# A change to a kernel

A Trainium2 kernel in raw Bass. Each change is traced through the code before it is run; then its result is given, and at the end why.

## The inputs

From the reference program:

~~~python
kernel_name = 'mk_adaln_ffn_d2_seqx_r8_23f270'
~~~

The reference program's inputs, by name, type and shape:

~~~text
x: float32 [2, 512, 128]
cond_1024: float32 [2, 128]
mask_Bx1x1xS_ff0: float32 [2, 1, 1, 512]
L0_cond_c_attn_w: float32 [128, 384]
L0_cond_c_attn_b: float32 [384]
L0_cond_c_proj_w: float32 [128, 128]
L0_cond_c_proj_b: float32 [128]
L0_cond_uk_w: float32 [128, 128]
L0_cond_uk_b: float32 [128]
L0_cond_uv_w: float32 [128, 128]
L0_cond_uv_b: float32 [128]
L0_ffn_expert_tokens: float32 [8, 128]
L0_ffn_W1: float32 [8, 128, 512]
L0_ffn_b1: float32 [8, 512]
L0_ffn_W2: float32 [8, 512, 512]
L0_ffn_b2: float32 [8, 512]
L0_ffn_W3: float32 [8, 512, 128]
L0_ffn_b3: float32 [8, 128]
L1_cond_weight: float32 [1, 128, 128, 1]
L1_ffn_gate_w: float32 [128, 8]
L1_ffn_c_fc: float32 [8, 128, 512]
L1_ffn_fc_bias: float32 [8, 1, 512]
L1_ffn_c_proj: float32 [8, 512, 128]
L1_ffn_proj_bias: float32 [8, 1, 128]
~~~

## The kernel

This version passes the check below. Parts that the changes do not touch are left out, as marked.

~~~python
from contextlib import ExitStack
import concourse.bass as bass
from concourse import mybir
ALU = mybir.AluOpType
ACT = mybir.ActivationFunctionType
F32 = mybir.dt.float32
BF16 = mybir.dt.bfloat16
F16 = mybir.dt.float16
I32 = mybir.dt.int32
U32 = mybir.dt.uint32
AX_X = mybir.AxisListType.X
P = 128
B, S, D = 2, 512, 128
R = S // P
# ... lines 15 to 18 left out
E = 8
HID = 512
HC = HID // P
# ... lines 22 to 31 left out
NB = (2 * B * S + E * (P - 1)) // P
CAP = int(1.25 * B * S * 2 / E)
CT = -(-CAP // P)
# ... lines 35 to 44 left out
LEAD, UNROLL = 3, 4
LOOPS = (NB - LEAD - 4) // UNROLL
REST = LEAD + LOOPS * UNROLL
# ... lines 48 to 63 left out
def build(nc, x, cond, mask, attn_w, attn_b, proj_w, proj_b, uk_w, uk_b, uv_w, uv_b,
          et, W1, b1, W2, b2, W3, b3, l1w, gate_w, c_fc, fc_b, c_proj, pr_b, out):
    ctx = ExitStack()
    with ctx:
# ... lines 68 to 74 left out
        x0_d = dram("x0_slots", (E * SLOTS0, 2 * D + 2), F16)
        x1_d = dram("x1_slots", (DUMP1 + P, D + 1), F32)
        y0_d = dram("y0_rows", (FREE1, D), F32)
        y1_d = dram("y1_rows", (FREE1 + E * CT * P, D), F32)
        def sb(name, shape, dt=F32, stack=ctx):
            return stack.enter_context(nc.sbuf_tensor(name, shape, dt))
        w2_sb = [[sb(f"w2_sb{k}{q}", [P, E * HID], F16) for q in range(2)] for k in range(HC)]
        zeros = w2_sb[HC - 1][0]
        w1_sb = [[sb(f"w1_sb{m}{q}", [P, E * P], F16) for q in range(2)] for m in range(HC)]
        w_ring = [sb(f"w_ring{n}", [P, E, P]) for n in range(W_RING)]
        x_sb = sb("x_sb", [P, B, R, D])
        sent = sb("sent", [P, B, 2, R, D + 1])
        ident = sb("ident", [P, P])
        identh = sb("identh", [P, P], F16)
# ... lines 89 to 93 left out
        gate_sb = sb("gate_sb", [P, E])
        wc_sb = sb("wc_sb", [P, B, P])
        wcT_sb = sb("wcT_sb", [P, B, P])
        iota_e = sb("iota_e", [P, R, E])
        base0 = sb("base0", [P, E])
# ... lines 99 to 104 stand in the diff
        is_free = sb("is_free", [P, CT])
        top_v = sb("top_v", [P, B, R, 8])
        top_i = sb("top_i", [P, B, R, 8], U32)
        top_f = sb("top_f", [P, B, R, 8])
        oh = sb("oh", [P, 2, B, R, E])
        ohsum = sb("ohsum", [P, B, R, E])
        cnt = sb("cnt", [P, 2, B, E])
        cntb = sb("cntb", [P, 2, B, E], BF16)
        rank = sb("rank", [P, 2, B, R, E])
        pick = sb("pick", [P, 2, B, R, E])
        slot_f = sb("slot_f", [P, 2, B, R])
        rank_f = sb("rank_f", [P, 2, B, R])
        keep = sb("keep", [P, 2, B, R])
        slot0 = sb("slot0", [P, 2, B, R], I32)
        slot1 = sb("slot1", [P, 2, B, R], I32)
# ... lines 120 to 177 left out
        b3_sb = sb("b3_sb", [P, E * D])
        fc_sb = sb("fc_sb", [P, E, HID])
        cp_sb = sb("cp_sb", [P, E, HC, D])
        prb_sb = sb("prb_sb", [P, E, D])
        back = sb("back", [P, 2, B, R, D])
# ... lines 183 to 185 left out
        xcT = sb("xcT", [P, B, R, P])
# ... lines 187 to 200 left out
        (x_in, rows_in, wqkv_in, uk_in, cond_in, mask_in, misc_in, b3_in, w_hi, w_lo, l1w_in,
         zero_out) = sems(
            "x_in rows_in wqkv_in uk_in cond_in mask_in misc_in b3_in w_hi w_lo l1w_in "
            "zero_out")
        w_in = [sem(f"w_in{n}") for n in range(W_RING)]
        pool_step, dve_step, act_step, ident_ready, consts, zeroed = sems(
            "pool_step dve_step act_step ident_ready consts zeroed")
# ... lines 208 to 215 left out
        a_done, a_used, m_parts, s_done, exp_done, pv_done, o_ready, cnt_ready, slot_ready, tab_ready = sems(
            "a_done a_used m_parts s_done exp_done pv_done o_ready cnt_ready slot_ready tab_ready")
        qka_in = [sem(f"qka_in{n}") for n in range(2)]
        qkb_in = [sem(f"qkb_in{n}") for n in range(2)]
        sent0, tx_done, xgT_ready, mm1_done, gelu1_done, h1_ready, mm2_done, gelu2_done, h2_ready, \
            mm3_done, y_ready = sems(
                "sent0 tx_done xgT_ready mm1_done gelu1_done h1_ready mm2_done gelu2_done h2_ready "
                "mm3_done y_ready")
        hi1_ready, hi2_ready, z_copied, tz_done = sems("hi1_ready hi2_ready z_copied tz_done")
# ... lines 225 to 233 stand in the diff
        tg_in = [sem(f"tg_in{n}") for n in range(2)]
        z_out = [sem(f"z_out{n}") for n in range(2)]
        back1_in = [sem(f"back1_in{n}") for n in range(B)]
        def stepper(eng, stepped):
            steps = 0
            def step(ins):
                nonlocal steps
                steps += 1
                ins.then_inc(stepped, 1)
                eng.wait_ge(stepped, steps)
# ... lines 244 to 254 left out
        def b_pieces():
            out = [[] for _ in range(groups + 1)]
            for c in range(groups * KC + 1):
                n, kc = divmod(c, KC)
# ... lines 259 to 261 left out
                if c:
                    out[n] += [("pv", *divmod(c - 1, KC))]
            out[groups - 1] += out.pop()
            return out
        def tail(b):
            out = [("on", b, 0), ("on", b, 1), ("onT", b, 0), ("on", b, 2), ("onT", b, 1), ("on", b, 3),
                   ("onT", b, 2), ("onT", b, 3)]
            return out + [("aT", b), ("route", b), ("a", b), ("count", b)]
        def merged(one, two):
            at = sorted([((i + 0.5) / len(one), 0, p) for i, p in enumerate(one)]
                        + [((i + 0.5) / len(two), 1, p) for i, p in enumerate(two)], key=lambda q: q[:2])
# ... lines 273 to 275 left out
        for n in range(groups + LAG):
            first = a_pieces(n) if n < groups + 1 else []
            if n == groups - 1:
                first = first + tail(0)
            schedule += merged(first, by_group[n - LAG] if n >= LAG else [])
        schedule += tail(1) + [("total",)]
        a_order = [p for p in schedule if p[0] not in ("s", "pv")]
        a_at = {p: i for i, p in enumerate(a_order)}
        pair = [ctx.enter_context(nc.psum_tensor(f"pair{n}", [P, 2, 512], F32)) for n in range(2)]
# ... lines 285 to 290 stand in the diff
            return n * (NU + 1) + k
        def p_index(n, k):
            return n * NU + k - 1
        def chunk_of(w):
            n, k = divmod(w, NU)
# ... lines 296 to 300 left out
        def table(eng, row, first, n):
            _, values = nc.values_load_multi_w_load_instructions(
                tab[0:1, row, bass.ds(first, n)], engines=[eng], min_val=0,
                max_val=(E - 1) if row == 0 else E * SLOTS0 - P,
                skip_runtime_bounds_check_because="the table's values are clamped when it is made")
            return values
        def w_tile(n):
            cols_of = lambda c: slice(c * P, (c + 1) * P)
            by_expert = lambda t, at: t[:, :].rearrange("p (e n) -> p e n", e=E)[:, :, at]
            if n < HC * HC:
                k, m = divmod(n, HC)
# ... lines 312 to 320 left out
        def _(sp):
            sp.dma_start(x_sb[:, :, :, :], x.rearrange("b (p r) d -> p b r d", r=R)).then_inc(x_in, 16)
            for at_row, n, src in (
# ... lines 324 to 332 left out
                sp.dma_start(rows_sb[at_row:at_row + n, :], src).then_inc(rows_in, 16)
            def store_parts(b):
                for i in range(2):
                    n = 2 * b + i
                    sp.wait_ge(parts_ready, n + 1)
# ... lines 338 to 342 left out
            sp.wait_ge(consts, 1)
# ... lines 344 to 350 left out
            sp.wait_ge(mask_ready, 1)
# ... lines 352 to 356 left out
            def rows_stored(b):
                sp.wait_ge(rows_out[2 * b], 16 * len(Q_PART))
                sp.wait_ge(rows_out[2 * b + 1], 16 * len(K_PART))
                sp.wait_ge(krest_out[b], 16 * 6)
            def load_a(n):
                b, g = divmod(n, NG)
                if n >= 2:
                    sp.wait_ge(a_done, a_at[("score", n - 2, KC - 1, G // 2 - 1)] + 1)
                sp.dma_start(qa[:, n % 2], q_rows_d[b][:, g * G:(g + 1) * G, :]).then_inc(qka_in[n % 2], 16)
                sp.dma_start(ka[:, n % 2], k_rows_d[b][0:MAX_ROW, g * G:(g + 1) * G, :]
                             ).then_inc(qka_in[n % 2], 16)
            def load_b(n):
                b, g = divmod(n, NG)
                if n >= 2:
                    sp.wait_ge(s_done, s_index(n - 1, 0))
                sp.dma_start(qb[0:MAX_ROW, n % 2], q_rows_d[b][:, g * G:(g + 1) * G, :]
                             ).then_inc(qkb_in[n % 2], 16)
                sp.dma_start(kb[:, n % 2], k_rows_d[b][:, g * G:(g + 1) * G, :]).then_inc(qkb_in[n % 2], 16)
                sp.wait_ge(a_used, a_at[("maxT", n)] + 1)
                for m in range(3):
                    sp.dma_start(qb[MAX_ROW + m:MAX_ROW + m + 1, n % 2], mrow[m * G:(m + 1) * G, n % 2, :]
# ... lines 378 to 384 left out
            sp.wait_ge(a_done, 1)
            sp.wait_ge(a_used, 1)
# ... lines 387 to 390 left out
            def load_block(j, c, first):
                i, s, _ = block_of(j, c)
                if later(i, 2):
                    sp.wait_ge(xgT_ready, i - 1)
                sp.dma_start(xg[:, s], x0_d[bass.ds(first, P), :]
                             ).then_inc(xg_in[s], 16)
            def collect(src, signals):
                by_token = src[1:FREE1].rearrange("(k b p r) d -> k b p r d", k=2, b=B, r=R)
# ... lines 399 to 404 stand in the diff
            first = table(mybir.EngineType.SP, 1, 0, LEAD)
            for i in range(LEAD):
                load_block(0, i, first[i])
            with sp.Fori(0, LOOPS) as j:
                first = table(mybir.EngineType.SP, 1, UNROLL * j + LEAD, UNROLL)
                for n in range(UNROLL):
                    load_block(j, LEAD + n, first[n])
            first = table(mybir.EngineType.SP, 1, REST, NB - REST)
            for i in range(REST, NB):
                load_block(0, i, first[i - REST])
            for s in range(2):
                sp.wait_ge(y_out[s], 16 * ((NB - s + 1) // 2))
            collect(y0_d, back_in)
            def load_expert(e):
                if e >= 2:
                    sp.wait_ge(tgT_ready, e - 1)
                whole = e * CAP + (CT - 1) * P
                sp.dma_start(tg[:, e % 2, 0:CT - 1], x1_d[e * CAP:whole, :]
                             .rearrange("(c p) d -> p c d", p=P)).then_inc(tg_in[e % 2], 16)
                sp.dma_start(tg[0:LAST, e % 2, CT - 1], x1_d[whole:whole + LAST, :]
                             ).then_inc(tg_in[e % 2], 16)
            sp.wait_ge(sent1, 16 * B * R * 2)
            for e in range(E):
                load_expert(e)
            for s in range(2):
                sp.wait_ge(z_out[s], 16 * CT * (E // 2))
            collect(y1_d, back1_in)
            for b in range(B):
                sp.wait_ge(r_ready, R * (b + 1))
                sp.dma_start(out[b].rearrange("(p r) d -> p r d", r=R), x_sb[:, b]).then_inc(out_sent, 16)
            sp.wait_ge(out_sent, 16 * B)
        @block.gpsimd
        def _(pool):
            step = stepper(pool, pool_step)
            step(pool.memset(ident[:, :], 0.0))
            pool.affine_select(out=ident[:, :], in_=ident[:, :], compare_op=ALU.not_equal, fill=1.0, base=0,
                               pattern=[[-1, P]], channel_multiplier=1).then_inc(ident_ready, 1)
            for t, v in ((identb, 0.0), (identh, 0.0), (causal_a, 0.0), (causal_b, 0.0), (tri, 1.0),
                         (onesb, 1.0), (hmask, 1.0)):
                last = pool.memset(t[:, :], v)
# ... lines 445 to 474 left out
            for b in range(B):
                for k in range(2):
                    pool.iota(sent[:, b, k].bitcast(I32)[:, :, D], [[1, R]], base=1 + (k * B + b) * S,
                              channel_multiplier=R)
            pool.iota(free_row[:, :, :], [[CT * P, E], [P, CT]], base=FREE1, channel_multiplier=1, **any_f)
            pool.iota(dump[:, :], [[0, 1]], base=DUMP1, channel_multiplier=1, **any_f).then_inc(consts, 1)
# ... lines 481 to 489 left out
            x0_clear = x0_d.rearrange("(n p w) c -> n p w c", p=P, w=CLEAR_ROWS)
            x1_clear = x1_d[0:DUMP1].rearrange("(p w) d -> p w d", p=P)
            y1_clear = y1_d[1:FREE1].rearrange("(p w) d -> p w d", p=P)
            def zero_rows(n, width):
                return zeros[:, 0:width].rearrange("p (o c) -> p o c", o=1).broadcast_to([P, n, width])
            clears = [(x0_clear[n], zero_rows(CLEAR_ROWS, 2 * D + 2)) for n in range(N_CLEAR - 2)]
            clears += [(x1_clear, zero_rows(DUMP1 // P, 2 * D + 2).bitcast(F32)),
                       (y1_clear, zero_rows(2 * B * S // P, 2 * D).bitcast(F32))]
            for n in range(W_TILES - W_RING):
# ... lines 499 to 534 stand in the diff
                    k = P if c < CT - 1 else LAST
                    pool.indirect_dma_start(
                        y1_d, bass.IndirectOffsetOnAxis(ap=id1[0:k, e % 4, c:c + 1], axis=0),
                        z_sb[0:k, e % 2, c, :], None).then_inc(z_out[e % 2], 16)
        @block.scalar
        def _(act):
# ... lines 541 to 543 left out
            act.dma_start(vb_bc[:, :], attn_b[2 * D:3 * D].partition_broadcast(P)).then_inc(misc_in, 16)
            act.dma_start(lw_sb, l1w.rearrange("a o i c -> (a o) (i c)")).then_inc(cond_in, 16)
            for b in range(B):
                act.dma_start(cond_bc[:, b, :], cond[b].partition_broadcast(P)).then_inc(cond_in, 16)
            act.dma_start(mask_sb[:, :], mask.rearrange("b i j s -> (b i j) s")).then_inc(mask_in, 16)
            act.dma_start(proj_sb[:, :], proj_w).then_inc(misc_in, 16)
            act.dma_start(projb_bc[:, :], proj_b.partition_broadcast(P)).then_inc(misc_in, 16)
            act.dma_start(gate_sb[:, :], gate_w).then_inc(misc_in, 16)
            act.wait_ge(var_ready, 1)
            act.activation(nrm[:, :, 2], nrm[:, :, 1], ACT.Sqrt).then_inc(sqrt_ready, 1)
            for n in range(2 * B):
                b, i = divmod(n, 2)
# ... lines 556 to 558 left out
                act.copy(part[:, n, 0, 0:w], src).then_inc(hi_ready, 1)
                act.wait_ge(mid_ready, n + 1)
                act.copy(part[:, n, 1, 0:w], res[:, i, 0:w]).then_inc(act_step, 1)
            def high_part(n):
                act.wait_ge(w_in[n % W_RING], 16 * (n // W_RING + 1))
                if n == (HC - 1) * HC:
# ... lines 565 to 570 stand in the diff
                    continue
                _, n, k = piece
                v = s_index(n, k)
                if v in high_at:
                    high_part(high_at.index(v))
                act.wait_ge(s_done, v + 1)
                if k == 0:
                    if n >= 2:
                        act.wait_ge(pv_done, (n - 2) * KC + 1)
                    act.activation(pimg[:, n % 2, :], bank(4 + v % 3), ACT.Exp).then_inc(exp_done, 1)
# ... lines 581 to 586 left out
                act.activation(p_ring[:, w % P_RING, 0:width], bank(4 + v % 3)[:, 0:width], ACT.Exp
                               ).then_inc(exp_done, 1)
            act.wait_ge(pv_done, groups * KC)
            act.wait_ge(a_done, a_at[("on", B - 1, R - 1)] + 1)
            for n in range(W_EARLY, W_TILES):
                high_part(n)
            def hidden_units(i, e, got, to, bias_row, done):
                for c in range(HC):
                    ins = act.activation(to[:, c * P:(c + 1) * P], got[:, c * P:(c + 1) * P], ACT.Gelu,
                                         bias=cols[:, bass.ds(e * HC + (bias_row + c), 1)], scale=DOWN)
# ... lines 597 to 602 left out
                hidden_units(i, e, bank(1 + s), h32[:, 0], ROW_B1, gelu1_done)
            def gelu2(j, c, e):
                i, s, _ = block_of(j, c)
                act.wait_ge(tz_done, i + 1)
# ... lines 607 to 612 stand in the diff
            gelu1(0, 0, of[0])
            gelu1(0, 1, of[1])
            for i in range(LEAD):
# ... lines 616 to 621 left out
                    gelu2(j, LEAD + n, of[n])
            of = table(mybir.EngineType.Activation, 0, REST, NB - REST)
            for i in range(REST, NB):
# ... lines 625 to 630 stand in the diff
                for c in range(HC):
                    act.wait_ge(fc_done, e * HC + c + 1)
                    if e >= 2 and c == 0:
                        act.wait_ge(z_done, e - 1)
                    act.activation(hT[:, e % 2, c, :], bank(2 + c % 2)[:, 0:CAP], ACT.Gelu,
# ... lines 636 to 638 left out
        def _(pe):
            mm, tr = pe.matmul, pe.transpose
            pe.wait_ge(ident_ready, 1)
            pe.wait_ge(x_in, 16)
            for b in range(B):
                for r in range(R):
                    ins = tr(bank(b)[:, r * P:(r + 1) * P], x_sb[:, b, r, :], ident[:, :])
# ... lines 646 to 648 left out
            tr(bank(2)[:, 0:N_ROWS], rows_sb[0:N_ROWS, :], ident[0:N_ROWS, 0:N_ROWS])
            tr(bank(2)[:, P:2 * P], uk_sb, ident[:, :])
            tr(bank(2)[:, 2 * P:3 * P], uv_sb, ident[:, :]).then_inc(cols_done, 1)
            pe.wait_ge(xT_ready, 1)
            pe.wait_ge(wqkv_in, 16)
            mm(bank(4), wqkv[:, 0:D], xT[:, 0, :], start=True, stop=True).then_inc(qkv_done, 1)
            mm(bank(5), wqkv[:, D:2 * D], xT[:, 0, :], start=True, stop=True).then_inc(qkv_done, 1)
# ... lines 656 to 660 left out
            mm(bank(6), wqkv[:, 0:D], xT[:, 1, :], start=True, stop=True).then_inc(qkv_done, 1)
            mm(bank(7), wqkv[:, D:2 * D], xT[:, 1, :], start=True, stop=True).then_inc(qkv_done, 1)
# ... lines 663 to 693 left out
            def score(n, t, hp):
# ... lines 695 to 697 left out
                for i in range(2):
                    j = 2 * hp + i
                    to = a_bank(("score", n, t, hp))[:, i, :]
# ... lines 701 to 704 left out
            def second_scores(n, k):
                v = s_index(n, k)
                to = bank(4 + v % 3)
# ... lines 708 to 742 left out
            for piece in schedule:
# ... lines 744 to 750 left out
                if a_at[piece] >= 2:
                    pe.wait_ge(a_used, a_at[piece] - 1)
                to = a_bank(piece)[:, 0, :]
                if kind == "score":
                    ins = score(*arg)
                elif kind == "maxT":
                    pe.wait_ge(m_parts, arg[0] + 1)
                    to = to.bitcast(BF16)
# ... lines 759 to 766 left out
                elif kind == "onT":
                    b, r = arg
                    pe.wait_ge(a_used, a_at[("on", b, r)] + 1)
                    ins = tr(to[:, 0:P], on_sb[:, r % 2].rearrange("p h d -> p (h d)"), ident[:, :])
                elif kind == "aT":
                    b, = arg
                    pe.wait_ge(misc_in, 64)
                    pe.wait_ge(a_used, a_at[("onT", b, R - 1)] + 1)
# ... lines 775 to 780 left out
                elif kind == "route":
                    b, = arg
                    pe.wait_ge(a_used, a_at[("aT", b)] + 1)
# ... lines 784 to 795 left out
                ins.then_inc(a_done, 1)
            def transpose_x(j, c):
# ... lines 798 to 801 left out
                to = bank(0).bitcast(F16)
# ... lines 803 to 845 left out
            pe.wait_ge(a_used, len(a_order))
# ... lines 847 to 871 left out
            for i in range(REST, NB):
                second_layer(0, i, of[i + 1 - REST])
                if i + 2 < NB:
                    first_layer(0, i + 2, of[i + 3 - REST])
                if i + 3 < NB:
                    transpose_x(0, i + 3)
# ... lines 878 to 906 stand in the diff
                    pe.wait_ge(tgT_ready, e - 1)
                for c in range(CT):
                    k = P if c < CT - 1 else LAST
                    ins = tr(bank(e % 2)[:, c * P:c * P + k], tg[0:k, e % 2, c, 0:D], ident[0:k, 0:k])
                ins.then_inc(tt_done, 1)
            def hidden(e):
                pe.wait_ge(tgT_ready, e + 1)
                for c in range(HC):
# ... lines 915 to 917 left out
                    mm(bank(2 + c % 2)[:, 0:CAP], fc_sb[:, e, c * P:(c + 1) * P], tgT[:, e % 2, :],
                       start=True, stop=True).then_inc(fc_done, 1)
            def project(e):
# ... lines 921 to 923 left out
                for t in range(CT):
                    k = P if t < CT - 1 else LAST
                    for c in range(HC):
# ... lines 927 to 933 stand in the diff
            for e in range(E):
                if e + 1 < E:
                    hidden(e + 1)
# ... lines 937 to 940 left out
        def _(dve):
            step = stepper(dve, dve_step)
            tt, ts, copy = dve.tensor_tensor, dve.tensor_scalar, dve.tensor_copy
# ... lines 944 to 946 left out
            for b in range(B):
                step(dve.scalar_tensor_tensor(out=wc_sb[:, b, :], in0=lw_sb, scalar=float(D) ** -0.5,
                                              in1=cond_bc[:, b, :], op0=ALU.mult, op1=ALU.mult))
                step(dve.tensor_tensor_reduce(out=sq_sb, in0=wc_sb[:, b, :], in1=wc_sb[:, b, :], scale=1.0,
                                              scalar=0.0, op0=ALU.mult, op1=ALU.add,
                                              accum_out=nrm[:, b, 0:1]))
            ts(nrm[:, :, 1], nrm[:, :, 0], 1e-8, None, ALU.add).then_inc(var_ready, 1)
            dve.wait_ge(mask_in, 16)
            step(copy(mpart[:, 0, :], mask_sb[:, :]))
            step(tt(mres[:, :], mask_sb[:, :], mpart[:, 0, :], ALU.subtract))
            step(copy(mpart[:, 1, :], mres[:, :]))
            tt(mpart[:, 2, :], mres[:, :], mpart[:, 1, :], ALU.subtract).then_inc(mask_ready, 1)
# ... lines 959 to 965 left out
            copy(uvT, bank(2)[:, 2 * P:3 * P]).then_inc(cols_ready, 1)
# ... lines 967 to 976 left out
            def residue(n):
# ... lines 978 to 981 left out
                tt(res[:, i, 0:w], src, part[:, n, 0, 0:w], ALU.subtract).then_inc(mid_ready, 1)
# ... lines 983 to 1001 left out
            ts(vplace, place, vimg[:, 0:1], None, ALU.mult).then_inc(vplace_ready, 1)
# ... lines 1003 to 1005 left out
            for b in range(B):
                dve.wait_ge(v_done, b + 1)
                tt(v_sb[:, b, :, :, 0:HD], bank(b).rearrange("p (k h d) -> p k h d", k=KC, h=H),
                   vb_bc[:, :].rearrange("p (o h d) -> p o h d", o=1, h=H).broadcast_to([P, KC, H, HD]),
                   ALU.add).then_inc(v_ready, 1)
# ... lines 1011 to 1013 left out
            ts(vplace, place, vimg[:, 1:2], None, ALU.mult).then_inc(vplace_ready, 1)
# ... lines 1015 to 1034 left out
            copy(wcT_sb[:, :, :].rearrange("p b i -> p (b i)"), bank(3)[:, 0:B * P]).then_inc(wcT_ready, 1)
            dve.wait_ge(simg_ready, 1)
            def low_part(n):
                dve.wait_ge(w_hi, n + 1)
                _, (hi, lo) = w_tile(n)
                dve.scalar_tensor_tensor(out=lo, in0=w_ring[n % W_RING][:, :, :], scalar=W_UP, in1=hi,
                                         op0=ALU.mult, op1=ALU.subtract).then_inc(w_lo, 1)
            def maxima(n, first, last):
                b, g = divmod(n, NG)
                mine = slice(g * G, (g + 1) * G)
                if first == 0:
                    dve.wait_ge(a_used, a_at[("score", n, KC - 1, G // 2 - 1)] + 1)
                    if n:
                        dve.wait_ge(a_done, a_at[("maxT", n - 1)] + 1)
                for at_step in range(first, last):
# ... lines 1050 to 1059 left out
                    else:
                        tt(mp[:, :, 2, :], mr[:, :, :], mp[:, :, 1, :], ALU.subtract).then_inc(m_parts, 1)
# ... lines 1062 to 1073 left out
            for piece in schedule:
# ... lines 1075 to 1079 left out
                if kind == "pv":
                    n, kc = arg
                    if kc == KC - 1:
                        dve.wait_ge(pv_done, (n + 1) * KC)
                        if n >= O_RING:
                            dve.wait_ge(a_done, a_at[("on", (n - O_RING) // NG, R - 1)] + 1)
                        copy(o_sb[:, n % O_RING, :], bank(7)).then_inc(o_ready, 1)
                    continue
                dve.wait_ge(a_done, a_at[piece] + 1)
                got = a_bank(piece)
                flat = got[:, 0, :]
                if kind == "score":
                    n, t, hp = arg
                    b, g = divmod(n, NG)
                    dve.tensor_reduce(mA[:, b, t, g * G + 2 * hp:g * G + 2 * hp + 2],
                                      got[:, :, 0:(t + 1) * P], AX_X, ALU.max).then_inc(a_used, 1)
# ... lines 1096 to 1099 left out
                elif kind == "maxT":
# ... lines 1101 to 1103 left out
                    copy(mrow[:, n % 2, :], flat.bitcast(BF16)[0:3 * G, 0:S]).then_inc(a_used, 1)
                elif kind == "on":
                    b, r = arg
                    view = flat.rearrange("p (h c) -> p h c", c=32)
                    dve.wait_ge(a_used, a_at[piece])
                    step(dve.reciprocal(rden[:, :], view[:, :, HD]))
                    tt(on_sb[:, r % 2], view[:, :, 0:HD],
                       rden[:, :].rearrange("p (h o) -> p h o", o=1).broadcast_to([P, H, HD]), ALU.mult
                       ).then_inc(a_used, 1)
                elif kind == "onT":
                    b, r = arg
                    copy(onT[:, r, :], flat[:, 0:P]).then_inc(a_used, 1)
                elif kind == "aT":
                    b, = arg
                    ts(aT[:, :, :].rearrange("p r q -> p (r q)"), flat, cols[:, ROW_PROJ:ROW_PROJ + 1], None,
                       ALU.add).then_inc(a_used, 1)
                elif kind == "a":
                    b, = arg
                    tt(a_sb[:, :, :], flat.rearrange("p (r d) -> p r d", r=R),
                       projb_bc[:, :].rearrange("p (o d) -> p o d", o=1).broadcast_to([P, R, D]), ALU.add
                       ).then_inc(a_used, 1)
                    dve.wait_ge(a_used, a_at[piece] + 1)
# ... lines 1126 to 1130 left out
                elif kind == "route":
                    b, = arg
                    copy(lg[:, b].rearrange("p r e -> p (r e)"), flat[:, 0:R * E]).then_inc(a_used, 1)
                    dve.wait_ge(a_used, a_at[piece] + 1)
# ... lines 1135 to 1138 left out
                    copy(cntb[:, 0, b, :], cnt[:, 0, b, :]).then_inc(cnt_ready, 1)
                elif kind == "count":
                    b, = arg
                    tt(rank[:, 0, b, 0, :], flat[:, 0:E], base0[:, :], ALU.add).then_inc(a_used, 1)
                    dve.wait_ge(a_used, a_at[piece] + 1)
# ... lines 1144 to 1149 left out
                    copy(slot0[:, :, b, :], slot_f[:, :, b, :]).then_inc(slot_ready, 1)
                else:
                    tot = flat[0:1, 0:E]
                    tt(nbge[:, :, :], tcut[:, :, :],
                       tot.rearrange("p (e o) -> p e o", o=1).broadcast_to([1, E, SLOTS0 // P]), ALU.is_lt
                       ).then_inc(a_used, 1)
                    dve.wait_ge(a_used, a_at[piece] + 1)
# ... lines 1157 to 1180 left out
            def copy_z(j, c):
# ... lines 1182 to 1185 left out
                copy(z32[:, :], bank(3)).then_inc(z_copied, 1)
            def split_1(j, c):
# ... lines 1188 to 1191 left out
                ts(h1[:, s, 0, :], h32[:, 0], IN_UP, None, ALU.mult).then_inc(hi1_ready, 1)
                dve.wait_ge(hi1_ready, i + 1)
                dve.scalar_tensor_tensor(out=h1[:, s, 1, :], in0=h32[:, 0], scalar=IN_UP, in1=h1[:, s, 0, :],
                                         op0=ALU.mult, op1=ALU.subtract).then_inc(h1_ready, 1)
            def split_2(j, c):
# ... lines 1197 to 1200 left out
                ts(h2[:, s, 0, :], h32[:, 1], IN_UP, None, ALU.mult).then_inc(hi2_ready, 1)
                dve.wait_ge(hi2_ready, i + 1)
                dve.scalar_tensor_tensor(out=h2[:, s, 1, :], in0=h32[:, 1], scalar=IN_UP, in1=h2[:, s, 0, :],
                                         op0=ALU.mult, op1=ALU.subtract).then_inc(h2_ready, 1)
# ... lines 1205 to 1217 left out
            dve.wait_ge(b3_in, 16)
# ... lines 1219 to 1240 left out
            for i in range(REST, NB):
                copy_z(0, i)
                if i + 3 < NB:
                    copy_x(0, i + 3)
                if i + 2 < NB:
                    split_1(0, i + 2)
# ... lines 1247 to 1298 stand in the diff
            def copy_t(e):
                dve.wait_ge(tt_done, e + 1)
                if e >= 2:
# ... lines 1302 to 1305 left out
                step(ts(is_free[:, :], ids[:, :, D], 0.0, None, ALU.is_equal))
                step(tt(is_free[:, :], is_free[:, :], free_row[:, e, :], ALU.mult))
                tt(id1[:, e % 4, :], is_free[:, :], ids[:, :, D], ALU.add)
                copy(tgT[:, e % 2, :], bank(e % 2)[:, 0:CAP]).then_inc(tgT_ready, 1)
            def add_bias(e):
                dve.wait_ge(z_done, e + 1)
                if e >= 2:
                    dve.wait_ge(z_out[e % 2], 16 * CT * (e // 2))
                got = bank(4 + e % 2)
                tt(z_sb[:, e % 2, 0:CT - 1, :], got[:, 0:(CT - 1) * D].rearrange("p (c d) -> p c d", d=D),
# ... lines 1316 to 1322 stand in the diff
                if e + 2 < E:
                    copy_t(e + 2)
                add_bias(e)
            for q in range(B * R):
                b, r = divmod(q, R)
                if r == 0:
                    dve.wait_ge(back1_in[b], 32)
                step(dve.scalar_tensor_tensor(out=x_sb[:, b, r, :], in0=back[:, 0, b, r, :],
                                              scalar=p_sb[:, 0, b, r:r + 1], in1=x_sb[:, b, r, :],
                                              op0=ALU.mult, op1=ALU.add))
                dve.scalar_tensor_tensor(out=x_sb[:, b, r, :], in0=back[:, 1, b, r, :],
                                         scalar=p_sb[:, 1, b, r:r + 1], in1=x_sb[:, b, r, :],
                                         op0=ALU.mult, op1=ALU.add).then_inc(r_ready, 1)
# ... lines 1336 to 1358 left out
~~~

## The check

Each version is built for the chip and then run in the instruction-level simulator with its race detector on. The run must end, and the outputs must be finite and agree with the reference within bounds. A version can fail by a data race, a semaphore race, a deadlock, NaN or inf, wrong values, a read of memory that it has not written, or a refusal by the build. The simulator fills memory that was never written with NaN and refuses most reads of bytes that still belong to an earlier tile.

## Change 1, to the kernel above

~~~diff
--- before.py
+++ after.py
@@ -99,6 +99,7 @@
         base1 = sb("base1", [P, E])
         tcut = sb("tcut", [1, E, SLOTS0 // P])
         bidx = sb("bidx", [1, NB, E])
+        warm = sb("warm", [P, 2])
         dump = sb("dump", [P, 1])
         lg = sb("lg", [P, B, R, E])
         free_row = sb("free_row", [P, E, CT])
@@ -225,9 +226,9 @@
         xg_in = [sem(f"xg_in{n}") for n in range(2)]
         y_out = [sem(f"y_out{n}") for n in range(2)]
         back_in = [sem(f"back_in{n}") for n in range(B)]
-        x1_ready, xc_done, xc_ready, lg_done, lg_ready, cnt1_ready, rank1_done, slot1_ready, dl_ready, \
+        x1_ready, xc_done, xc_ready, xcT_ready, lg_done, cnt1_ready, rank1_done, slot1_ready, dl_ready, \
             th_ready, sent1 = sems(
-                "x1_ready xc_done xc_ready lg_done lg_ready cnt1_ready rank1_done slot1_ready dl_ready "
+                "x1_ready xc_done xc_ready xcT_ready lg_done cnt1_ready rank1_done slot1_ready dl_ready "
                 "th_ready sent1")
         tt_done, tgT_ready, fc_done, hT_ready, z_done, z_ready, r_ready, out_sent = sems(
             "tt_done tgT_ready fc_done hT_ready z_done z_ready r_ready out_sent")
@@ -285,6 +286,7 @@
         single = [ctx.enter_context(nc.psum_tensor(f"bank{n}", [P, 512], F32)) for n in range(4, 8)]
         def bank(n):
             return pair[n // 2][:, n % 2, :] if n < 4 else single[n - 4][:, :]
+        XC_BANKS = (0, 1, 4, 5)
         def a_bank(piece):
             return pair[a_at[piece] % 2]
         def s_index(n, k):
@@ -399,6 +401,8 @@
                 for b in range(B):
                     for k in range(2):
                         sp.dma_start(back[:, k, b], by_token[k, b]).then_inc(signals[b], 16)
+            sp.wait_ge(a_done, a_at[("on", B - 1, R - 1)] + 1)
+            sp.dma_start(b3_sb[:, :], b3.rearrange("e d -> (e d)").partition_broadcast(P)).then_inc(b3_in, 16)
             sp.wait_ge(tab_ready, 1)
             sp.wait_ge(a_used, len(a_order))
             sp.wait_ge(sent0, 16 * B * R * 2)
@@ -499,36 +503,40 @@
                 load_weights(n + W_RING)
                 if n < len(clears):
                     pool.dma_start(*clears[n]).then_inc(zero_out, 16)
-            def dispatch(b, slots, dst, signal):
+            def dispatch(b, k, slots, dst, signal):
                 for r in range(R):
-                    for k in range(2):
-                        row = sent[:, b, k, r, :]
-                        pool.indirect_dma_start(
-                            dst, bass.IndirectOffsetOnAxis(ap=slots[:, k, b, r:r + 1], axis=0),
-                            row.bitcast(F16) if dst is x0_d else row, None).then_inc(signal, 16)
+                    row = sent[:, b, k, r, :]
+                    pool.indirect_dma_start(
+                        dst, bass.IndirectOffsetOnAxis(ap=slots[:, k, b, r:r + 1], axis=0),
+                        row.bitcast(F16) if dst is x0_d else row, None).then_inc(signal, 16)
             pool.wait_ge(zero_out, 16 * N_CLEAR)
             pool.wait_ge(slot_ready, 1)
-            dispatch(0, slot0, x0_d, sent0)
+            for k in range(2):
+                dispatch(0, k, slot0, x0_d, sent0)
             pool.wait_ge(slot_ready, 2)
-            pool.dma_start(b3_sb[:, :], b3.rearrange("e d -> (e d)").partition_broadcast(P)
-                           ).then_inc(b3_in, 16)
-            dispatch(1, slot0, x0_d, sent0)
-            pool.wait_ge(a_used, len(a_order))
-            pool.dma_start(fc_sb[:, :, :], c_fc.rearrange("e p n -> p e n")).then_inc(l1w_in, 16)
-            pool.dma_start(cp_sb[:, :, :, :], c_proj.rearrange("e (c p) n -> p e c n", p=P)
-                           ).then_inc(l1w_in, 16)
-            pool.dma_start(prb_sb[:, :, :].rearrange("p e d -> p (e d)"),
-                           pr_b.rearrange("e o d -> (e o d)").partition_broadcast(P)).then_inc(l1w_in, 16)
+            for k in range(2):
+                dispatch(1, k, slot0, x0_d, sent0)
             for i in range(NB):
+                if i < E // 2:
+                    two = slice(2 * i, 2 * i + 2)
+                    pool.dma_start(fc_sb[:, two, :], c_fc[two].rearrange("e p n -> p e n")).then_inc(l1w_in, 16)
+                    pool.dma_start(cp_sb[:, two], c_proj[two].rearrange("e (c p) n -> p e c n", p=P)
+                                   ).then_inc(l1w_in, 16)
+                if i == E // 2:
+                    pool.dma_start(prb_sb[:, :, :].rearrange("p e d -> p (e d)"),
+                                   pr_b.rearrange("e o d -> (e o d)").partition_broadcast(P)
+                                   ).then_inc(l1w_in, 16)
                 if i:
                     pool.wait_ge(y_out[(i - 1) % 2], 16 * ((i - 1) // 2 + 1))
                 pool.wait_ge(y_ready, i + 1)
                 pool.indirect_dma_start(
                     y0_d, bass.IndirectOffsetOnAxis(ap=id_now[:, i % 2:i % 2 + 1], axis=0),
                     y_sb[:, i % 2, :], None).then_inc(y_out[i % 2], 16)
-            pool.wait_ge(slot1_ready, 1)
-            for b in range(B):
-                dispatch(b, slot1, x1_d, sent1)
+            for n in range(2 * B):
+                k, b = divmod(n, B)
+                if n < 2:
+                    pool.wait_ge(slot1_ready, n + 1)
+                dispatch(b, k, slot1, x1_d, sent1)
             for e in range(E):
                 pool.wait_ge(z_ready, e + 1)
                 for c in range(CT):
@@ -565,6 +573,8 @@
                     act.wait_ge(zero_out, 16 * N_CLEAR)
                 act.activation(w_tile(n)[1][0], w_ring[n % W_RING][:, :, :], ACT.Copy, scale=W_UP
                                ).then_inc(w_hi, 1)
+            act.wait_ge(ident_ready, 1)
+            act.activation(warm[:, 0:1], ident[:, 0:1], ACT.Exp)
             act.wait_ge(parts_ready, 2 * B)
             for piece in schedule:
                 if piece[0] != "s":
@@ -607,6 +617,7 @@
                 if later(i, 1):
                     act.wait_ge(h2_ready, i)
                 hidden_units(i, e, bank(4), h32[:, 1], ROW_B2, gelu2_done)
+            act.activation(warm[:, 1:2], ident[:, 0:1], ACT.Gelu)
             act.wait_ge(tab_ready, 1)
             act.wait_ge(a_used, len(a_order))
             of = table(mybir.EngineType.Activation, 0, 0, LEAD + 2)
@@ -625,6 +636,11 @@
                 if i + 2 < NB:
                     gelu1(0, i + 2, of[i + 2 - REST])
                 gelu2(0, i, of[i - REST])
+            for w in range(B * R // 2):
+                b, r = divmod(2 * w, R)
+                act.wait_ge(xc_done, w + 1)
+                act.copy(xcT[:, b, r:r + 2, :].rearrange("p r n -> p (r n)"),
+                         bank(XC_BANKS[w])[:, 2 * D:4 * D]).then_inc(xcT_ready, 1)
             act.wait_ge(dl_ready, 1)
             act.activation(th[:, :, :], dl[:, :, :], ACT.Tanh, scale=0.5).then_inc(th_ready, 1)
             for e in range(E):
@@ -878,29 +894,34 @@
                 transpose_z(0, i)
                 third_layer(0, i - 1, of[i - REST])
             third_layer(0, NB - 1, of[NB - REST])
-            for q in range(B * R):
-                b, r = divmod(q, R)
-                pe.wait_ge(x1_ready, q + 1)
-                if q >= 2:
-                    pe.wait_ge(xc_ready, q - 1)
-                mm(bank(q % 2)[:, 0:D], wcT_sb[:, b, :], x_sb[:, b, r, :], start=True, stop=True)
-                mm(bank(q % 2)[:, D:2 * D], x_sb[:, b, r, :], wcT_sb[:, b, :], start=True, stop=True
-                   ).then_inc(xc_done, 1)
-                if q:
-                    pe.wait_ge(xc_ready, q)
-                    ins = mm(bank(2)[:, (q - 1) * E:q * E], xcT[:, (q - 1) // R, (q - 1) % R, :],
-                             gate_sb[:, :], start=True, stop=True)
-            pe.wait_ge(xc_ready, B * R)
-            mm(bank(2)[:, (B * R - 1) * E:B * R * E], xcT[:, B - 1, R - 1, :], gate_sb[:, :], start=True,
-               stop=True).then_inc(lg_done, 1)
-            pe.wait_ge(cnt1_ready, 1)
+            def logits(b):
+                for r in range(R):
+                    pe.wait_ge(xcT_ready, b * (R // 2) + r // 2 + 1)
+                    ins = mm(bank(2 + b)[:, r * E:(r + 1) * E], xcT[:, b, r, :], gate_sb[:, :], start=True,
+                             stop=True)
+                ins.then_inc(lg_done, 1)
+            for w in range(B * R // 2):
+                b, r = divmod(2 * w, R)
+                pe.wait_ge(x1_ready, 2 * w + 2)
+                to = bank(XC_BANKS[w])
+                for i in range(2):
+                    mm(to[:, i * D:(i + 1) * D], wcT_sb[:, b, :], x_sb[:, b, r + i, :], start=True, stop=True)
+                    ins = mm(to[:, (2 + i) * D:(3 + i) * D], x_sb[:, b, r + i, :], wcT_sb[:, b, :],
+                             start=True, stop=True)
+                ins.then_inc(xc_done, 1)
+                if w == R // 2:
+                    logits(0)
+            logits(1)
             c1 = cntb[:, :, :, :].rearrange("p k b e -> p (k b) e")
             for n in range(2 * B):
-                to = bank(3)[:, n * E:(n + 1) * E]
+                if n < 2:
+                    pe.wait_ge(cnt1_ready, n + 1)
+                to = bank(6 if n == 0 else 7)[:, n * E:(n + 1) * E]
                 ins = mm(to, tri[:, :], c1[:, n, :], start=True, stop=(n == 0))
                 for before in range(n):
                     ins = mm(to, onesb[:, :], c1[:, before, :], start=False, stop=(before == n - 1))
-            ins.then_inc(rank1_done, 1)
+                if n in (0, 2 * B - 1):
+                    ins.then_inc(rank1_done, 1)
             def transpose_t(e):
                 pe.wait_ge(tg_in[e % 2], 32 * (e // 2 + 1))
                 if e >= 2:
@@ -927,7 +948,7 @@
                         ins = mm(bank(4 + e % 2)[0:k, t * P:t * P + D], hT[:, e % 2, c, t * P:t * P + k],
                                  cp_sb[:, e, c, :], start=(c == 0), stop=(c == HC - 1))
                 ins.then_inc(z_done, 1)
-            pe.wait_ge(l1w_in, 48)
+            pe.wait_ge(l1w_in, 16 * (E + 1))
             transpose_t(0)
             hidden(0)
             transpose_t(1)
@@ -1247,52 +1268,60 @@
                 result(0, i - 1, of[i - REST])
                 split_2(0, i)
             result(0, NB - 1, of[NB - REST])
-            def copy_xc(q):
-                b, r = divmod(q, R)
-                dve.wait_ge(xc_done, q + 1)
-                copy(sent[:, b, :, r, 0:D],
-                     bank(q % 2)[:, 0:D].rearrange("p (o d) -> p o d", o=1).broadcast_to([P, 2, D]))
-                copy(xcT[:, b, r, :], bank(q % 2)[:, D:2 * D]).then_inc(xc_ready, 1)
-            for q in range(B * R):
-                b, r = divmod(q, R)
-                if r == 0:
-                    dve.wait_ge(back_in[b], 32)
-                    step(tt(back[:, 0, b], back[:, 0, b], back[:, 1, b], ALU.add))
-                dve.scalar_tensor_tensor(out=x_sb[:, b, r, :], in0=back[:, 0, b, r, :], scalar=0.5,
-                                         in1=x_sb[:, b, r, :], op0=ALU.mult, op1=ALU.add
-                                         ).then_inc(x1_ready, 1)
-                if q:
-                    copy_xc(q - 1)
-            copy_xc(B * R - 1)
+            for b in range(B):
+                dve.wait_ge(back_in[b], 32)
+                step(tt(back[:, 0, b], back[:, 0, b], back[:, 1, b], ALU.add))
+                for r in range(R):
+                    dve.scalar_tensor_tensor(out=x_sb[:, b, r, :], in0=back[:, 0, b, r, :], scalar=0.5,
+                                             in1=x_sb[:, b, r, :], op0=ALU.mult, op1=ALU.add
+                                             ).then_inc(x1_ready, 1)
             dve.memset(tg[:, :, CT - 1, :], 0.0)
-            dve.wait_ge(lg_done, 1)
-            step(copy(lg[:, :, :, :].rearrange("p b r e -> p (b r e)"), bank(2)[:, 0:B * R * E]))
-            for b in range(B):
+            def copy_xc(w):
+                b, r = divmod(2 * w, R)
+                dve.wait_ge(xc_done, w + 1)
+                got = bank(XC_BANKS[w])[:, 0:2 * D].rearrange("p (r d) -> p r d", d=D)
+                for k in range(2):
+                    ins = copy(sent[:, b, k, r:r + 2, 0:D], got)
+                ins.then_inc(xc_ready, 1)
+            def choices(b):
+                dve.wait_ge(lg_done, b + 1)
+                step(copy(lg[:, b].rearrange("p r e -> p (r e)"), bank(2 + b)[:, 0:R * E]))
                 choose(b)
-            step(dve.tensor_reduce(cnt[:, :, :, :].rearrange("p k b e -> p (k b) e"),
-                                   oh[:, :, :, :, :].rearrange("p k b r e -> p (k b) e r"), AX_X, ALU.add))
-            copy(cntb[:, :, :, :], cnt[:, :, :, :]).then_inc(cnt1_ready, 1)
+                step(dve.tensor_reduce(cnt[:, :, b, :], oh[:, :, b].rearrange("p k r e -> p k e r"), AX_X,
+                                       ALU.add))
+                copy(cntb[:, :, b, :], cnt[:, :, b, :]).then_inc(cnt1_ready, 1)
+            def slots(first, last, got):
+                n = last - first
+                sets = "p k b r e -> p (k b) r e"
+                rank_s = rank[:, :, :, :, :].rearrange(sets)[:, first:last]
+                oh_s = oh[:, :, :, :, :].rearrange(sets)[:, first:last]
+                step(copy(rank_s[:, :, 0, :], got.rearrange("p (q e) -> p q e", e=E)))
+                for r in range(1, R):
+                    step(tt(rank_s[:, :, r, :], rank_s[:, :, r - 1, :], oh_s[:, :, r - 1, :], ALU.add))
+                flat4 = lambda t: t.rearrange("p q r e -> p (q r) e")
+                flat3 = lambda t: t[:, :, :, :].rearrange("p k b r -> p (k b r)")[:, first * R:last * R]
+                pick_f = flat4(pick[:, :, :, :, :].rearrange(sets)[:, first:last])
+                step(tt(pick_f, flat4(oh_s), flat4(rank_s), ALU.mult))
+                step(dve.tensor_reduce(flat3(rank_f), pick_f, AX_X, ALU.add))
+                ts(flat3(keep), flat3(rank_f), float(CAP), None, ALU.is_lt)
+                step(tt(pick_f, flat4(oh_s), base1[:, :].rearrange("p (o e) -> p o e", o=1).broadcast_to(
+                    [P, n * R, E]), ALU.mult))
+                step(dve.tensor_reduce(flat3(slot_f), pick_f, AX_X, ALU.add))
+                step(tt(flat3(slot_f), flat3(slot_f), flat3(rank_f), ALU.add))
+                step(dve.scalar_tensor_tensor(out=flat3(slot_f), in0=flat3(slot_f), scalar=dump[:, 0:1],
+                                              in1=flat3(keep), op0=ALU.subtract, op1=ALU.mult))
+                ts(flat3(slot1), flat3(slot_f), dump[:, 0:1], None, ALU.add).then_inc(slot1_ready, 1)
+            copy_xc(0)
+            copy_xc(1)
+            choices(0)
+            dve.wait_ge(rank1_done, 1)
+            slots(0, 1, bank(6)[:, 0:E])
+            copy_xc(2)
+            copy_xc(3)
+            choices(1)
+            dve.wait_ge(rank1_done, 2)
+            slots(1, 2 * B, bank(7)[:, E:2 * B * E])
             tt(dl[:, :, :], top_v[:, :, :, 0], top_v[:, :, :, 1], ALU.subtract).then_inc(dl_ready, 1)
-            dve.wait_ge(rank1_done, 1)
-            by_kb = rank[:, :, :, :, :].rearrange("p k b r e -> p (k b) r e")
-            oh_kb = oh[:, :, :, :, :].rearrange("p k b r e -> p (k b) r e")
-            step(copy(by_kb[:, :, 0, :], bank(3)[:, 0:2 * B * E].rearrange("p (q e) -> p q e", e=E)))
-            for r in range(1, R):
-                step(tt(by_kb[:, :, r, :], by_kb[:, :, r - 1, :], oh_kb[:, :, r - 1, :], ALU.add))
-            whole = [P, 2 * B * R, E]
-            oh_f = oh[:, :, :, :, :].rearrange("p k b r e -> p (k b r) e")
-            pick_f = pick[:, :, :, :, :].rearrange("p k b r e -> p (k b r) e")
-            flat3 = lambda t: t[:, :, :, :].rearrange("p k b r -> p (k b r)")
-            step(tt(pick_f, oh_f, rank[:, :, :, :, :].rearrange("p k b r e -> p (k b r) e"), ALU.mult))
-            step(dve.tensor_reduce(flat3(rank_f), pick_f, AX_X, ALU.add))
-            step(tt(pick_f, oh_f, base1[:, :].rearrange("p (o e) -> p o e", o=1).broadcast_to(whole),
-                    ALU.mult))
-            step(dve.tensor_reduce(flat3(slot_f), pick_f, AX_X, ALU.add))
-            step(ts(flat3(keep), flat3(rank_f), float(CAP), None, ALU.is_lt))
-            step(tt(flat3(slot_f), flat3(slot_f), flat3(rank_f), ALU.add))
-            step(ts(flat3(slot_f), flat3(slot_f), dump[:, 0:1], None, ALU.subtract))
-            step(tt(flat3(slot_f), flat3(slot_f), flat3(keep), ALU.mult))
-            ts(flat3(slot1), flat3(slot_f), dump[:, 0:1], None, ALU.add).then_inc(slot1_ready, 1)
             dve.wait_ge(th_ready, 1)
             ts(p_sb[:, 0], th[:, :, :], 0.5, 0.5, ALU.mult, ALU.add)
             step(ts(p_sb[:, 1], th[:, :, :], -0.5, 0.5, ALU.mult, ALU.add))
@@ -1316,7 +1345,7 @@
                    prb_sb[:, e:e + 1, :].broadcast_to([P, CT - 1, D]), ALU.add)
                 tt(z_sb[0:LAST, e % 2, CT - 1, :], got[0:LAST, (CT - 1) * D:CT * D], prb_sb[0:LAST, e, :],
                    ALU.add).then_inc(z_ready, 1)
-            dve.wait_ge(l1w_in, 48)
+            dve.wait_ge(l1w_in, 16 * (E + 1))
             copy_t(0)
             copy_t(1)
             for e in range(E):
~~~

### Trace

1. Hunks in order.
 - `warm` [P,2] is added, 8 bytes per partition.
 - `lg_ready` leaves the semaphore list and `xcT_ready` enters it.
 - `XC_BANKS = (0, 1, 4, 5)` is new.
 - The b3 load moves from the Pool queue to SP, behind a wait on `a_done`.
 - `dispatch` takes `k`. The fc/cp/prb loads are split over the first trips of the block loop, and the second dispatch runs in four parts.
 - ACT gets two warming activations and four `xcT` copies.
 - PE computes two rows per bank, with logits per batch in banks 2 and 3 and ranks in banks 6 and 7.
 - The `l1w_in` thresholds change.
 - DVE does all x1 updates first, then `copy_xc`, `choices` and `slots`.

2. Warm activations. `ident[:, 0:1]` is written by Pool, and its last write increments `ident_ready`. ACT waits for 1 on it. The two outputs use different columns and nothing reads them. Func, shape and memory are legal.

3. Semaphore names. Do any printed lines still use `lg_ready`? None do. `xc_ready` is still incremented, but its printed waits went with the old PE loop, so extra increments block nobody.

4. The b3 load on SP. The wait is `a_done >= a_at[("on",1,3)]+1`, and the attention loads come before it in SP order. PE reaches that piece without needing anything SP issues later, so no cycle forms. DVE still waits `b3_in >= 16`, and one DMA gives 16. Does b3_sb share bytes with an attention buffer? `sb` has a `stack` argument, so it may, but lines 120 to 177 are left out. At that wait PE has read `o_sb` for the last time, so every pv product, exp and score is over. `on_sb`, `onT`, `aT`, `a_sb` and the router buffers are still live. ACT starts its late weight tiles on the same condition. An overlap with those live buffers cannot be seen; this stays a residual risk.

5. fc/cp/prb loads. Trips i=0..3 issue two DMAs each with `two` = 0:2, 2:4, 4:6, 6:8, giving 8. Trip i=4 issues prb, for 9 in total. NB = (2048+1016)//128 = 23, so trip 4 exists. 9·16 = 144 = 16*(E+1), which is what PE and DVE now wait for. All nine increments are needed, so no partial count can satisfy the wait. The shapes are [P,2,512] and [P,2,4,128] on both sides. The wait on `a_used` for the whole order is gone, leaving `slot_ready >= 2`. That increment follows DVE's count of batch 1, itself behind `a_done` for every earlier piece. Only ("total",) is still open. Its printed operands `tcut` and `tot` are a tile of the outer stack and PSUM. The left-out lines are not guessed at.

6. First dispatch. Both batches still issue 16 indirect DMAs on `sent0`, 256, matching SP's `16 * B * R * 2`. Only the order of k and r changed.

7. x1 updates. DVE waits `back_in[b] >= 32`, adds with a step, then does four updates; `x1_ready` runs 1..8. PE waits 2, 4, 6, 8 for w=0..3. For w=0 it reads `x_sb[:,0,0]` and `[:,0,1]`, for w=2 `x_sb[:,1,0]` and `[:,1,1]`, for w=3 `[:,1,2]` and `[:,1,3]`. Each is covered.

8. Banks 0, 1, 4, 5 at the first write. ACT read bank 4 in gelu2 and banks 1 and 2 in gelu1. DVE's splits follow those reads, and DVE's x1 increments come after `result(0, NB - 1, ...)`. Hence earlier readers are finished. Each matmul has start and stop set in disjoint columns, so clearing the written bits of a finished product costs nothing.

9. Readers of an xc bank. ACT waits `xc_done >= w+1` and reads columns 256:512. DVE waits the same value and reads 0:256 twice. Nothing orders the two reads. PSUM — Partial Sum Buffer in the Trainium skill says that two engines in one bank and quadrant collide on silicon, reads against reads included. No byte is written by either, so a detector of conflicting memory accesses has nothing to report; one that models the bank rule for reads would report B. The printed lines do not settle which. Values in the simulator would be right either way.

10. `xcT` and logits. ACT writes `xcT[:,b,r:r+2,:]` from the two [P,P] products, 256 columns. Logits r=0..3 of b=0 wait `xcT_ready` 1,1,2,2, and of b=1 wait 3,3,4,4. Logits(0) is issued after w=2, whose x1 inputs need only DVE work that precedes every `copy_xc`. ACT needs only `xc_done`. No cycle. DVE reads bank 2 after `lg_done` 1 while PE may write bank 3, a different bank. Lines of batch 1 are read after `lg_done` 2.

11. Counting and ranks. `choices(0)` writes `cntb[:, :, 0]` and signals 1. PE n=0 reads set 0 = (k0,b0), written, and writes bank 6. n=1 waits for 2, then bank 7 columns 8:16; n=2 16:24; n=3 24:32. `rank1_done` increments at n=0 and n=3. Could n=1 clear bits of an open sum? Each group closes before the next starts. Does DVE read bank 6 beside a PE write? PE has moved to bank 7, so no. Order of waits: rank1_done 1, then choices(1) needing `lg_done` 2, already issued before n=0. PE's wait for `cnt1_ready` 2 is met by choices(1). The chain ends.

12. `slots(0,1)`: got is [P,8], viewed as [P,1,8]. `slots(1,4)`: [P,24], viewed as [P,3,8]. The merged (k b) sets have uniform stride, and `[first*R:last*R]` is 0:4, then 4:16. `keep` is written without a step; its reader comes after several stepped instructions. VectorE's queue is strict FIFO and the later semaphore completes behind it. `pick_f` is overwritten only after the stepped reduce. The fused (slot_f − dump)·keep, plus dump, equals the old three instructions on small exact integers.

13. Second dispatch. n=0 is (k0,b0), wait 1: `slot1` set 0 is ready, and `sent` of batch 0 is filled by `copy_xc(0)` and `(1)`, both ahead of the signal. n=1 waits 2, after `copy_xc(2)`, `(3)` and sets 1..3. DVE's later writes touch sent of batch 1 and slot1 columns 4:16, disjoint from DMAs in flight. Total sent1 is 256, matching SP.

14. Bank reuse by the last layer. Transposes use 0 and 1 after `tg_in`, which follows both slot1 signals, hence DVE's copies. ACT's copies were awaited through `xcT_ready`. Banks 2 to 5 are covered by the same chain. The `tg` memset precedes `slot1_ready` 2. `dl` reads `top_v` after both choices, and ACT waits for it after its four copies, so there is no cycle.

15. Weighing. Counts, shapes, tables of sets and bank lifetimes all close. Two doubts remain: the unordered ACT and DVE reads of one xc bank, and the unseen placement of b3_sb. The riskiest new access is Pool's scatter of set (k0,b0) while DVE still fills batch 1; `slots(0, 1, bank(6)[:, 0:E])` behind both `copy_xc` calls closes it. The forecast is a pass, with a data race as the alternative.

Verdict before the run: it passes the check (chance of passing: 70 in 100).

### Result

The version failed with a data race.

~~~text
PsumBankConflict: PSUM bank conflict (core 0): Activation READ(pair0) and the earlier DVE READ(pair0) both use PSUM bank 0, partitions 0-31, and nothing orders them: the earlier instruction is DVE instruction #514 and engine Activation is only synchronized with DVE instructions through #504.
Prior Instruction I-5652 : DVE TensorCopy out=[dt.float32@sent_set+516:[[2064, 128], [129, 2], [1, 128]]] in=[dt.float32@pair0_set:[[1024, 128], [1, 256]]]  update:S[xc_ready]++1
Current Instruction I-1848 : ACT TensorCopy wait:S[xc_done]>=1 out=[dt.float32@xcT_set:[[1024, 128], [1, 256]]] in=[dt.float32@pair0_set+256:[[1024, 128], [1, 256]]]  update:S[xcT_ready]++1
~~~

## Trying a fix

Step 9 found it: Activation's `xcT` copy, knowing DVE only through #504, reads bank 0 unordered with DVE #514. All four `XC_BANKS` need an order. DVE must wait on `xcT_ready`; the reverse deadlocks, since `copy_xc(2)` follows `rank1_done`, behind `logits(1)`.

~~~diff
--- before.py
+++ after.py
@@ -1280,4 +1280,5 @@
                 b, r = divmod(2 * w, R)
                 dve.wait_ge(xc_done, w + 1)
+                dve.wait_ge(xcT_ready, w + 1)
                 got = bank(XC_BANKS[w])[:, 0:2 * D].rearrange("p (r d) -> p r d", d=D)
                 for k in range(2):
~~~

`copy_xc(w)` now starts only after Activation's copy w has completed, for every one of the four banks. Activation's copies wait only for `xc_done`, and the matmuls behind it need x1 updates that DVE issues before any `copy_xc`, so no cycle forms. Counts and space stay as they were. What remains is a second fault hidden by the first, such as the placement of `b3_sb` or `fc_sb`; a pass is likelier. Chance of passing: 84 in 100.

The patched version passed the check.

The pass confirms that ordering Activation's copy before DVE's at all four `XC_BANKS` satisfies the check, which includes a deadlock test; it says nothing of a chip, where the patched version was not run. The patch cures the fault: one wait in `copy_xc` fixes the order of the two readers. Only banks 0 and 1 lacked an order. For banks 4 and 5, `copy_xc(2)` and `copy_xc(3)` already came after `rank1_done`, which PE first raises behind `logits(1)`, and that waits for `xcT_ready` 4, so the new wait adds nothing there. Nor must DVE be the one to wait: the reverse order deadlocks for banks 4 and 5, but for banks 0 and 1 alone it would form no cycle, because `copy_xc(0)` and `copy_xc(1)` wait only for `xc_done`.

The patch gives up the overlap of the two reads within banks 0 and 1. Sending the transposed products to banks 6 and 7 would part these two readers, but PE issues the products of w=0, 1 and 2 without waiting for Activation, so two of them would share a bank and PE could write one beside Activation's read of the other. That layout would need a wait of its own.

## Why change 1 failed

The deciding rule stands in the message and on the PSUM page: order is owed per bank and 32-partition quadrant, and disjoint columns do not lift it. Before the change DVE made both copies of a bank itself, in its own queue, so no second engine read there.

On silicon, by that page, overlapping reads raise `PSUM_COLLISION` and mostly return wrong data. Not run on hardware here.

The trace in hindsight. Step 9 found the very pair, then left it open instead of counting it as a fault. It cited the bank rule and weighed two detectors, one of conflicting memory accesses that "has nothing to report" and one that models the bank rule for reads. The run shows that this check applies the bank rule to reads. Right values in the simulator, which the step expected, do not answer a rule about order. Its sentence "Nothing orders the two reads" is true of banks 0 and 1 but false of banks 4 and 5, where `xcT_ready` and `rank1_done` order them through PE.

Step 15 carried the doubt on as unsettled and ranked the scatter by Pool as the riskiest access instead. Step 14's remark that ACT's copies were awaited orders later bank users, not the DVE read beside them. The second doubt, where `b3_sb` lies, concerns an SP load that the patched version keeps unchanged, and its run reported no fault there.

To carry over. When two different engines among TensorE, ScalarE and VectorE touch one PSUM bank in the same quadrant, look for an order between them, counting reads against reads and ignoring columns. The order may run through a third engine, so follow each bank's semaphores before deciding which banks lack it.
